# A change to a kernel

A Trainium2 kernel in raw Bass. Each change is traced through the code before it is run; then its result is given, and at the end why.

## The inputs

From the reference program:

~~~python
kernel_name = 'mk_perceiver_d1_seqx_r8_3b9205'
~~~

The reference program's inputs, by name, type and shape:

~~~text
x: float32 [32, 64, 512]
ctx_4096: float32 [32, 128, 512]
L0_xattn_Wq_d: float32 [512, 64]
L0_xattn_W_qk: float32 [64, 512]
L0_xattn_Wkv_d: float32 [512, 32]
L0_xattn_Wv_u: float32 [32, 512]
L0_attn_Wqkv: float32 [512, 384]
L0_attn_bqkv: float32 [384]
L0_attn_Wo: float32 [128, 512]
L0_attn_bo: float32 [512]
L0_ffn_weight: float32 [512, 512]
L0_ffn_hadamard: float32 [512, 512]
~~~

## The kernel

This version passes the check below. Parts that the changes do not touch are left out, as marked.

~~~python
from contextlib import ExitStack
import numpy as np
import concourse.bass as bass
from concourse import mybir
F32 = mybir.dt.float32
BF16 = mybir.dt.bfloat16
ALU = mybir.AluOpType
ACT = mybir.ActivationFunctionType
AX = mybir.AxisListType
P = 128
B, SQ, SKV, E = 32, 64, 128, 512
PAIRS = B // 2
EC = E // P
NH, LAT = 16, 32
LQ = E // 8
D2 = E // 4
EPS = 1e-5
ROUND = 1.5 * 2.0 ** 23
QMAX, QMIN, FLOOR = 7.0, -8.0, 1e-5
LOOP = (2, 6)
def perceiver_kernel(nc, x_rows, x_cols, ctx_cols, wq_d, w_qk, wkv_d, wv_u, wqkv, bqkv, wo, bo, weight, hadamard, out):
    with ExitStack() as ctx:
        def sb(name, shape, dt=F32):
            return ctx.enter_context(nc.sbuf_tensor(name, shape, dt))
        def sem(name):
            return ctx.enter_context(nc.semaphore(name))
        wq_raw = sb("wq_raw", [P, EC, LQ])
        wq_c = sb("wq_c", [P, EC, LQ])
        wkv_s = sb("wkv_s", [P, EC, LAT])
# ... lines 30 to 49 left out
        ident = sb("ident", [P, P])
        ident_b = sb("ident_b", [P, P], BF16)
# ... lines 52 to 56 left out
        ct = sb("ct", [P, 2, EC, 2 * SKV])
# ... lines 58 to 62 left out
        lat = sb("lat", [P, P + 2 * SKV])
        q_t = sb("q_t", [P, 2, 2, EC, SQ])
        ckv = sb("ckv", [P, 2, 2 * SKV])
        ckv_k = sb("ckv_k", [P, 2, LAT])
# ... lines 67 to 84 left out
        v2 = sb("v2", [P, P])
        mx2 = sb("mx2", [P, 1])
        nmx2 = sb("nmx2", [P, 1])
        p2 = sb("p2", [P, P])
        sum2 = sb("sum2", [P, 1])
        rsum2 = sb("rsum2", [P, 1])
        p2t = sb("p2t", [P, P])
        o2t = sb("o2t", [P, P])
        x3 = sb("x3", [P, 2, E])
# ... lines 94 to 98 left out
        x3t = sb("x3t", [P, EC, P])
# ... lines 100 to 104 left out
        qi = sb("qi", [P, E], BF16)
        qi_t = sb("qi_t", [P, EC, P], BF16)
        prod = sb("prod", [P, E])
        res = sb("res", [P, 2, E])
        ps = ctx.enter_context(nc.psum_tensor("ps", [P, 8, 512], F32))
        B1, B2, B3, B4 = 4, 5, 6, 7
        def alone(i):
            return isinstance(i, int) and i <= 0
        def query_bank(i):
            return B2 if isinstance(i, int) and i == 0 else 0
        qit_bank = ps[:, B4, :].bitcast(BF16)[:, 0:E]
        ld_w = {k: sem("ld_" + k) for k in ("wq", "wkv", "wqk", "wv", "wqkv", "b", "wo", "w", "had")}
        ld_xt = [sem(f"ld_xt{i}") for i in range(2)]
        ld_ct = [sem(f"ld_ct{i}") for i in range(2)]
# ... lines 119 to 128 left out
        made = {k: sem("made_" + k) for k in (
            "lat", "qt", "ckv", "ckvk", "s", "pt", "u", "xo", "x2t", "qk", "v", "s2", "p2t", "o2t", "wo", "x3t", "had", "qit", "int")}
        read = {k: sem("read_" + k) for k in (
            "lat", "qt", "ckv", "ckvk", "pt", "u", "xo", "x2t", "qk", "v", "p2t", "o2t", "wo", "x3t", "had", "qit", "int")}
        done = {k: sem("done_" + k) for k in (
            "stat1", "mv1", "aux1", "qk_scale", "mx", "nmx", "exp", "sum", "rsum", "xm", "stat2", "mv2", "aux2", "rstd2",
            "x2n", "x2b", "mx2", "nmx2", "exp2", "rsum2", "stat3", "mv3", "aux3", "rstd3", "floor3", "amax", "step", "qinv",
            "qi", "qscale", "res")}
        def after(eng, s, pair, per=1):
            if isinstance(pair, int) and pair < 0:
                return
            eng.wait_ge(s, (pair + 1) * per)
        def pipeline(body):
            def at(i):
                body(i, i // 2, i % 2, 0 <= i + 1 < PAIRS, 0 <= i < PAIRS, 0 <= i - 1 < PAIRS, 0 <= i - 2 < PAIRS)
            for i in range(-1, 2 * LOOP[0]):
                at(i)
            return at
        def looped(eng, body):
            at = pipeline(body)
            with eng.Fori(*LOOP) as j:
                body(j * 2, j, 0, True, True, True, True)
                body(j * 2 + 1, j, 1, True, True, True, True)
            for i in range(2 * LOOP[1], PAIRS + 2):
                at(i)
        block = ctx.enter_context(nc.Block())
        @block.sync
        def _(sp):
            def load_queries(pair, par):
                sp.dma_start(xt[:, par], x_cols[bass.ds(pair, 1)].rearrange("o p c t -> (o p) c t")).then_inc(ld_xt[par], 16)
            def load_context(pair, par):
                sp.dma_start(ct[:, par], ctx_cols[bass.ds(pair, 1)].rearrange("o p c t -> (o p) c t")).then_inc(ld_ct[par], 16)
            def load_rows(pair, par):
                after(sp, read["xo"], pair - 2)
                sp.dma_start(xr[:, par], x_rows[bass.ds(pair, 1)].rearrange("o p e -> (o p) e")).then_inc(ld_xr[par], 16)
            def store(pair, par):
                after(sp, done["res"], pair)
                sp.dma_start(out[bass.ds(pair, 1)].rearrange("o p e -> (o p) e"), res[:, par]).then_inc(res_free[par], 16)
            sp.dma_start(wq_raw[:], wq_d.rearrange("(c p) n -> p c n", p=P)).then_inc(ld_w["wq"], 16)
            sp.dma_start(wkv_s[:], wkv_d.rearrange("(c p) n -> p c n", p=P)).then_inc(ld_w["wkv"], 16)
            load_queries(0, 0)
            load_context(0, 0)
            for r in range(2):
                sp.dma_start(wqk2[64 * r:64 * r + 64, :], w_qk).then_inc(ld_w["wqk"], 16)
            load_rows(0, 0)
            load_queries(1, 1)
            load_context(1, 1)
            for s in range(3):
                sp.dma_start(b_qkv[:, s:s + 1], bqkv.rearrange("(s p o) -> s p o", p=P, o=1)[s]).then_inc(ld_w["b"], 16)
            sp.dma_start(bo_row[:], bo.rearrange("(o n) -> o n", o=1).to_broadcast([P, E])).then_inc(ld_w["b"], 16)
            sp.dma_start(w_rows[:], weight.rearrange("(c p) n -> p c n", p=P)).then_inc(ld_w["w"], 16)
            sp.dma_start(wo_s[:], wo).then_inc(ld_w["wo"], 16)
            sp.wait_ge(zero_wv, 1)
            for r in range(4):
                sp.dma_start(wv_bd[32 * r:32 * r + 32, :, 32 * r:32 * r + 32],
                             wv_u.rearrange("l (c r d) -> l c r d", c=EC, r=4)[:, :, r, :]).then_inc(ld_w["wv"], 16)
            load_rows(1, 1)
            sp.dma_start(had_s[:], hadamard.rearrange("(c p) n -> p c n", p=P)).then_inc(ld_w["had"], 16)
            sp.dma_start(wqkv_s[:], wqkv.rearrange("(c p) n -> p c n", p=P)).then_inc(ld_w["wqkv"], 16)
            sp.wait_ge(made["lat"], 1)
            load_queries(2, 0)
            load_context(2, 0)
            def body(i, k, par, front, cross, self_, quant):
                pre = isinstance(i, int)
                if not pre or 3 <= i < PAIRS + 3:
                    store(i - 3, 1 - par)
                if not pre or 0 <= i < PAIRS - 3:
                    after(sp, made["lat"], i + 1)
                    if pre and i == 0:
                        load_queries(i + 3, 1)
                    elif par == 1:
                        load_queries(i + 3, 0)
                        if not pre or i + 4 < PAIRS:
                            load_queries(i + 4, 1)
                    load_context(i + 3, 1 - par)
                if not pre or 1 <= i < PAIRS - 1:
                    load_rows(i + 1, 1 - par)
            looped(sp, body)
            for h in range(2):
                sp.wait_ge(half_res, h + 1)
                cols = slice(h * E // 2, (h + 1) * E // 2)
                sp.dma_start(out[PAIRS - 1][:, cols], res[:, (PAIRS - 1) % 2, cols]).then_inc(last_stored, 16)
            sp.wait_ge(last_stored, 32)
            for par in range(2):
                sp.wait_ge(res_free[par], 16 * (1 + PAIRS // 2 - par))
        @block.gpsimd
        def _(pool):
            nc.gpsimd.memset(mean_w[:], 1.0 / E).then_inc(consts_set, 1)
            nc.gpsimd.memset(power[:], -0.5).then_inc(consts_set, 1)
            nc.gpsimd.memset(ident[:], 0.0).then_inc(ident_set, 1)
            nc.gpsimd.memset(ident_b[:], 0.0).then_inc(ident_set, 1)
            nc.gpsimd.memset(p2[:], 0.0).then_inc(consts_set, 1)
            pool.wait_ge(ident_set, 2)
            for m in (ident, ident_b):
                nc.gpsimd.affine_select(out=m[:], in_=m[:], compare_op=ALU.not_equal, fill=1.0, base=0,
                                        pattern=[[-1, P]], channel_multiplier=1).then_inc(ident_set, 1)
            nc.gpsimd.memset(wv_bd[:], 0.0).then_inc(zero_wv, 1)
            pool.wait_ge(consts_set, 3)
            for par in range(2):
                nc.gpsimd.memset(res[:, par, 0:1], 0.0).then_inc(res_free[par], 16)
            def hadamard_centred():
                pool.wait_ge(hmean_read, 1)
                for c in range(EC):
                    nc.gpsimd.tensor_tensor(had_s[:, c], had_s[:, c], had_mean[:], ALU.subtract).then_inc(had_ready, 1)
            def body(i, k, par, front, cross, self_, quant):
                if self_:
                    after(pool, done["aux2"], i - 1)
                    after(pool, done["x2n"], i - 2)
                    after(pool, made["x2t"], i - 2)
                    nc.gpsimd.tensor_tensor(rstd2[:], aux2[:, 0:1], power[:], ALU.pow).then_inc(done["rstd2"], 1)
                    pool.wait_ge(consts_set, 3)
                    after(pool, done["rstd2"], i - 1)
                    nc.gpsimd.tensor_scalar(x2n[:], x2[:], aux2[:, 1:2], rstd2[:], ALU.add, ALU.mult)\
                        .then_inc(done["x2n"], 1)
                if quant:
                    after(pool, done["aux3"], i - 2)
                    after(pool, done["step"], i - 3)
                    nc.gpsimd.tensor_tensor(rstd3[:], aux3[:], power[:], ALU.pow).then_inc(done["rstd3"], 1)
                    pool.wait_ge(consts_set, 3)
                    after(pool, done["rstd3"], i - 2)
                    nc.gpsimd.tensor_scalar(floor3[:], aux3[:], rstd3[:], FLOOR, ALU.mult, ALU.mult)\
                        .then_inc(done["floor3"], 1)
                if self_:
                    if isinstance(i, int) and i == 1:
                        pool.wait_ge(const_ready, 1)
                    after(pool, read["wo"], i - 2)
                    nc.gpsimd.tensor_tensor(x2b[:], x2[:], const_row[:], ALU.add).then_inc(done["x2b"], 1)
                if isinstance(i, int) and i == 1:
                    hadamard_centred()
                if front:
                    after(pool, done["aux1"], i + 1)
                    nc.gpsimd.tensor_tensor(qk_scale[:], aux1[:], power[:], ALU.pow).then_inc(done["qk_scale"], 1)
                if quant and not (isinstance(i, int) and i == PAIRS + 1):
                    after(pool, read["int"], i - 2)
                    pool.wait_ge(res_free[par], k * 16)
                    nc.gpsimd.tensor_tensor(res[:, par], prod[:], x3[:, par], ALU.add).then_inc(done["res"], 1)
            looped(pool, body)
        @block.scalar
        def _(act):
            def copy(dst, src):
                return nc.scalar.activation(dst, src, ACT.Copy)
            def body(i, k, par, front, cross, self_, quant):
                def exps(h0, h1):
                    for h in range(h0, h1):
                        last = nc.scalar.activation(prob[:, h, :], ps[:, h // 4, (h % 4) * P:(h % 4) * P + P], ACT.Exp,
                                                    bias=nmx[:, h:h + 1], scale=qk_scale[:])
                    return last
                def q_copy(slot, bank):
                    copy(q_t[:, slot], ps[:, bank, :].rearrange("p (c b q) -> p b c q", c=EC, b=2)).then_inc(read["qt"], 1)
                def pt_copy(r):
                    after(act, made["pt"], i * 4 + r)
                    copy(prob_t[:, r, :, :], ps[:, r, :].rearrange("p (c t) -> p c t", c=EC)).then_inc(read["pt"], 1)
                if cross:
                    after(act, done["nmx"], i * 2)
                    exps(0, 4)
                if quant:
                    after(act, made["x3t"], i - 2)
                    after(act, made["had"], i - 3)
                    copy(x3t[:], ps[:, B4, :].rearrange("p (c t) -> p c t", c=EC)).then_inc(read["x3t"], 1)
                if cross:
                    exps(4, 8).then_inc(done["exp"], 1)
                if front:
                    after(act, made["lat"], i + 1)
                    cols = slice(0 if alone(i) or par == 1 else P, P + 2 * SKV)
                    copy(lat[:, cols], ps[:, B2, cols]).then_inc(read["lat"], 1)
                if cross:
                    after(act, made["ckvk"], i)
                    after(act, made["u"], i - 1)
                    copy(ckv_k[:], ps[:, B3, 0:2 * P].rearrange("p (b l) -> p b l", b=2)[:, :, 0:LAT])\
                        .then_inc(read["ckvk"], 1)
                if cross:
                    after(act, done["nmx"], i * 2 + 1)
                    exps(8, 12)
                if self_:
                    after(act, made["x2t"], i - 1)
                    copy(x2t[:], ps[:, B2, :].rearrange("p (c t) -> p c t", c=EC)).then_inc(read["x2t"], 1)
                if cross:
                    exps(12, 16).then_inc(done["exp"], 1)
                    if isinstance(i, int) and i == 1:
                        act.wait_ge(hmean_made, 1)
                        copy(had_mean[:], ps[:, B4, :]).then_inc(hmean_read, 1)
                    pt_copy(0)
                    pt_copy(1)
                if self_:
                    after(act, made["qk"], i - 1)
                    if isinstance(i, int) and i == 1:
                        act.wait_ge(ld_w["b"], 64)
                    nc.scalar.activation(q2[:], ps[:, B1, 0:P], ACT.Identity, bias=b_qkv[:, 0:1])
                    nc.scalar.activation(k2[:], ps[:, B1, P:2 * P], ACT.Identity, bias=b_qkv[:, 1:2])\
                        .then_inc(read["qk"], 1)
                    after(act, made["v"], i - 1)
                    copy(v2[:], ps[:, B2, 0:P]).then_inc(read["v"], 1)
                if front and par == 1 and not alone(i):
                    act.wait_ge(made["qt"], k + 3)
                    q_copy(0, 0)
                if cross:
# ... lines 325 to 331 left out
                if self_:
                    after(act, done["nmx2"], i - 1)
                    after(act, done["rsum2"], i - 2)
                    for bb in range(2):
                        h = slice(64 * bb, 64 * bb + 64)
                        nc.scalar.activation(p2[h, h], ps[h, B3, 0:SQ], ACT.Exp, bias=nmx2[h, :], scale=float(D2) ** -0.5,
                                             accum_out=sum2[h, :]).then_inc(done["exp2"], 1)
                if front:
                    after(act, made["ckv"], i + 1)
                    copy(ckv[:, 1 - par], ps[:, B1, 0:2 * SKV]).then_inc(read["ckv"], 1)
                if self_:
                    after(act, made["p2t"], i - 1)
                    copy(p2t[:], ps[:, B3, 0:P]).then_inc(read["p2t"], 1)
                if isinstance(i, int) and i == 1:
                    act.wait_ge(row_made, 1)
                    copy(scale_row[:], ps[:, B4, :]).then_inc(row_read, 1)
                if cross:
                    after(act, made["u"], i)
                    after(act, made["xo"], i - 1)
                    copy(u_t[:], ps[:, B2, :].rearrange("p (c t) -> p c t", c=EC)).then_inc(read["u"], 1)
                if isinstance(i, int) and i == 0:
                    for half, bank in ((0, B4), (1, B3)):
                        act.wait_ge(ternt_made, half + 1)
                        copy(tern_t[:, 2 * half:2 * half + 2, :],
                             ps[:, bank, :].bitcast(BF16).rearrange("p (c o) -> p c o", c=2)).then_inc(ternt_read, 1)
                if self_:
                    after(act, made["o2t"], i - 1)
                    after(act, made["wo"], i - 2)
                    copy(o2t[:], ps[:, B3, 0:P]).then_inc(read["o2t"], 1)
            looped(act, body)
        @block.vector
        def _(dve):
            V = nc.vector
            dve.wait_ge(mean_made, 1)
            dve.wait_ge(ld_w["wq"], 16)
            V.tensor_tensor(wq_c[:], wq_raw[:], ps[:, B4, 0:LQ].unsqueeze(1).to_broadcast([P, EC, LQ]),
                            ALU.subtract).then_inc(wq_ready, 1)
            dve.wait_ge(ident_set, 4)
            V.tensor_reduce(fold[:], ident[:].rearrange("p (r l) -> p l r", r=4), AX.X, ALU.add).then_inc(fold_made, 1)
            dve.wait_ge(fold_made, 1)
            V.tensor_copy(fold4[:], fold[:].unsqueeze(1).to_broadcast([P, 4, LAT])).then_inc(fold_made, 1)
            def ternary():
                dve.wait_ge(ld_w["w"], 16)
                V.tensor_reduce(w_abs[:], w_rows[:], AX.X, ALU.add, apply_absolute_value=True).then_inc(wabs_done, 1)
                dve.wait_ge(wabs_done, 1)
                V.tensor_scalar(w_scale[:], w_abs[:], 1.0 / E, FLOOR, ALU.mult, ALU.max).then_inc(wscale_done, 1)
                dve.wait_ge(wscale_done, 1)
                V.tensor_scalar(w_half[:], w_scale[:], 0.5, None, ALU.mult)
                V.tensor_scalar(w_nhalf[:], w_scale[:], -0.5, None, ALU.mult).then_inc(whalf_done, 1)
                V.tensor_copy(w_wide[:], w_scale[:].unsqueeze(2).to_broadcast([P, EC, P])).then_inc(wide_done, 1)
                dve.wait_ge(whalf_done, 1)
                for c in range(EC):
                    if c:
                        dve.wait_ge(tern_done, c)
                    V.tensor_scalar(w_neg[:], w_rows[:, c, :], w_nhalf[:, c:c + 1], None, ALU.is_lt).then_inc(neg_done, 1)
                    dve.wait_ge(neg_done, c + 1)
                    V.scalar_tensor_tensor(tern[:, c, :], w_rows[:, c, :], w_half[:, c:c + 1], w_neg[:], ALU.is_gt,
                                           ALU.subtract).then_inc(tern_done, 1)
            def body(i, k, par, front, cross, self_, quant):
                def largest(pair, half):
                    h = slice(8 * half, 8 * half + 8)
                    V.tensor_reduce(mx[:, h], ps[:, 2 * half:2 * half + 2, :].rearrange("p r (c k) -> p (r c) k", c=EC),
                                    AX.X, ALU.max).then_inc(done["mx"], 1)
                    after(dve, done["qk_scale"], pair)
                    dve.wait_ge(done["mx"], pair * 2 + 1 + half)
                    V.tensor_scalar(nmx[:, h], mx[:, h], qk_scale[:], -1.0, ALU.mult, ALU.mult).then_inc(done["nmx"], 1)
                def sums(half):
                    h = slice(8 * half, 8 * half + 8)
                    dve.wait_ge(done["exp"], i * 2 + 1 + half)
                    V.tensor_reduce(sum_a[:, h], prob[:, h, :], AX.X, ALU.add).then_inc(done["sum"], 1)
                if self_:
# ... lines 403 to 418 left out
                    V.tensor_scalar(aux2[:, 1:2], mv2[:, 0:1], -1.0, None, ALU.mult)
                    V.tensor_scalar(aux2[:, 0:1], mv2[:, 1:2], EPS, None, ALU.add).then_inc(done["aux2"], 1)
                if cross:
                    largest(i, 1)
                if isinstance(i, int) and i == 0:
# ... lines 424 to 426 left out
                    dve.wait_ge(cb_made, 1)
                    V.tensor_tensor(const_row[:], ps[:, B4, :], bo_row[:], ALU.add).then_inc(const_ready, 1)
                if quant:
                    after(dve, read["wo"], i - 2)
                    V.bn_stats(stat3[:], x3[:, par]).then_inc(done["stat3"], 1)
                    dve.wait_ge(ld_w["wq"], 16)
                    after(dve, done["stat3"], i - 2)
                    V.bn_aggr(mv3[:], stat3[:]).then_inc(done["mv3"], 1)
                    after(dve, done["mv3"], i - 2)
                    after(dve, done["floor3"], i - 3)
                    V.tensor_scalar(aux3[:], mv3[:, 1:2], EPS, None, ALU.add).then_inc(done["aux3"], 1)
                    after(dve, made["had"], i - 2)
                    V.tensor_reduce(amax[:], ps[:, B4, :], AX.X, ALU.max, apply_absolute_value=True)\
# ... lines 440 to 447 left out
                    after(dve, done["qinv"], i - 2)
                    V.tensor_scalar(z[:], ps[:, B4, :], qinv[:], ROUND, ALU.mult, ALU.add).then_inc(read["had"], 1)
                    after(dve, read["had"], i - 2)
                    V.tensor_scalar(qi[:], z[:], ROUND, QMAX, ALU.subtract, ALU.min).then_inc(done["qi"], 1)
                if cross:
                    after(dve, done["rsum"], i - 1)
                    sums(0)
                    sums(1)
                if quant:
                    after(dve, made["qit"], i - 2)
                    V.tensor_scalar(qi_t[:], qit_bank.rearrange("p (c t) -> p c t", c=EC), QMIN, None, ALU.max)\
                        .then_inc(read["qit"], 1)
                if self_:
                    after(dve, made["s2"], i - 1)
                    V.tensor_reduce(mx2[:], ps[:, B3, 0:SQ], AX.X, ALU.max).then_inc(done["mx2"], 1)
                    after(dve, done["mx2"], i - 1)
                    V.tensor_scalar(nmx2[:], mx2[:], -float(D2) ** -0.5, None, ALU.mult).then_inc(done["nmx2"], 1)
                if front:
                    dve.wait_ge(ld_xr[1 - par], (k + par + 1) * 16)
                    after(dve, made["lat"], i + 1)
                    V.bn_stats(stat1[:], xr[:, 1 - par]).then_inc(done["stat1"], 1)
                    dve.wait_ge(ld_w["wq"], 16)
                    after(dve, done["stat1"], i + 1)
                    V.bn_aggr(mv1[:], stat1[:]).then_inc(done["mv1"], 1)
                    after(dve, done["mv1"], i + 1)
                    after(dve, done["qk_scale"], i)
                    V.tensor_scalar(aux1[:], mv1[:, 1:2], EPS, float(LAT), ALU.add, ALU.mult).then_inc(done["aux1"], 1)
                if cross:
                    after(dve, done["sum"], i, 2)
                    after(dve, done["xm"], i - 1)
                    V.reciprocal(rsum[:], sum_a[:].rearrange("p (r c) -> p c r", r=4)).then_inc(done["rsum"], 1)
                if self_:
                    after(dve, done["exp2"], i - 1, 2)
                    after(dve, read["wo"], i - 2)
                    V.reciprocal(rsum2[:], sum2[:]).then_inc(done["rsum2"], 1)
                if quant:
                    after(dve, read["int"], i - 3)
                    V.tensor_scalar(qscale[:], step_raw[:], rstd3[:], None, ALU.mult).then_inc(done["qscale"], 1)
                    if not (isinstance(i, int) and i == PAIRS + 1):
                        after(dve, made["int"], i - 2)
                    after(dve, done["qscale"], i - 2)
                    after(dve, done["res"], i - 3)
                    if isinstance(i, int) and i == 2:
                        dve.wait_ge(row_read, 1)
                    if isinstance(i, int) and i == PAIRS + 1:
                        for h in range(2):
# ... lines 494 to 498 left out
                            dve.wait_ge(half_prod, h + 1)
                            V.tensor_tensor(res[:, par, cols], prod[:, cols], x3[:, par, cols], ALU.add)\
                                .then_inc(half_res, 1)
                    else:
                        V.scalar_tensor_tensor(prod[:], ps[:, B4, :], qscale[:], scale_row[:], ALU.mult, ALU.mult)\
                            .then_inc(read["int"], 1)
                if front:
                    after(dve, made["s"], i + 1)
                    largest(i + 1, 0)
                if self_:
                    after(dve, made["wo"], i - 1)
                    after(dve, done["rsum2"], i - 1)
                    after(dve, done["x2b"], i - 1)
                    after(dve, done["res"], i - 3)
                    V.scalar_tensor_tensor(x3[:, 1 - par], ps[:, B3, :], rsum2[:], x2b[:], ALU.mult, ALU.add)\
                        .then_inc(read["wo"], 1)
            looped(dve, body)
        @block.tensor
        def _(pe):
            def keep_busy(count, bank):
                for _ in range(count):
                    pe.matmul(ps[:, bank, 0:P], mean_w[:], mean_w[:], start=True, stop=True)
# ... lines 521 to 529 left out
            def wide_bias():
                pe.wait_ge(bvw_done, 1)
                pe.wait_ge(ld_w["wo"], 16)
                pe.matmul(ps[:, B4, :], bv_wide[:], wo_s[:], start=True, stop=True).then_inc(cb_made, 1)
            def wide_scale():
                pe.wait_ge(wide_done, 1)
                pe.wait_ge(hmean_read, 1)
                for o in range(EC):
                    mm = pe.matmul(ps[:, B4, o * P:(o + 1) * P], w_wide[:, o, :], ident[:], start=True, stop=True)
                mm.then_inc(row_made, 1)
            def hadamard_mean():
                pe.wait_ge(ld_w["had"], 16)
                pe.wait_ge(ternt_read, 1)
                for c in range(EC):
                    mm = pe.matmul(ps[:, B4, :], mean_w[:], had_s[:, c, :], start=(c == 0), stop=(c == EC - 1))
                mm.then_inc(hmean_made, 1)
            def ternary_transposed(half, bank):
                pe.wait_ge(tern_done, EC)
                if half == 0:
                    pe.wait_ge(const_ready, 1)
                else:
                    pe.wait_ge(read["ckvk"], 1)
                for c in range(2):
                    for o in range(EC):
                        col = (EC * c + o) * P
                        mm = pe.transpose(ps[:, bank, :].bitcast(BF16)[:, col:col + P],
                                          tern[:, o, (2 * half + c) * P:(2 * half + c + 1) * P], ident_b[:])
                mm.then_inc(ternt_made, 1)
            def body(i, k, par, front, cross, self_, quant):
                first = isinstance(i, int)
                def transposed(r):
                    if r % 2 == 0:
                        pe.wait_ge(done["exp"], i * 2 + r // 2 + 1)
                    for c in range(EC):
                        mm = pe.transpose(ps[:, r, c * P:(c + 1) * P], prob[:, 4 * r + c, :], ident[:])
                    mm.then_inc(made["pt"], 1)
                if self_:
                    after(pe, read["u"], i - 1)
                    if first and i == 1:
                        pe.wait_ge(ld_w["wv"], 64)
                    for c in range(EC):
                        mm = pe.matmul(ps[:, B1, c * P:(c + 1) * P], u_t[:, c, :], wv_bd[:, c, :], start=True, stop=True)
                    mm.then_inc(made["xo"], 1)
                if front and alone(i):
                    pe.wait_ge(ld_xt[1 - par], 16)
                    for h in range(2):
                        for t in range(2):
                            c = 2 * t + h
                            pe.matmul(ps[64 * t:64 * t + 64, B2, 0:P], wq_c[:, c, :], xt[:, 1 - par, c, :],
                                      start=(h == 0), stop=(h == 1))
                elif front and par == 1:
                    for t in range(2):
                        pe.wait_ge(ld_xt[t], (k + 2) * 16)
                    for c in range(EC):
                        for t in range(2):
                            pe.matmul(ps[64 * t:64 * t + 64, B2, 0:P], wq_c[:, c, :], xt[:, t, c, :],
                                      start=(c == 0), stop=(c == EC - 1))
                if quant:
                    if first and i == PAIRS + 1:
                        keep_busy(3, 0)
                    after(pe, read["wo"], i - 2)
                    after(pe, read["int"], i - 3)
                    if first and i == 2:
                        pe.wait_ge(row_read, 1)
                    for c in range(EC):
                        mm = pe.transpose(ps[:, B4, c * P:(c + 1) * P], x3[:, par, c * P:(c + 1) * P], ident[:])
                    mm.then_inc(made["x3t"], 1)
                if front:
                    pe.wait_ge(ld_ct[1 - par], (k + par + 1) * 16)
                    if first and i == -1:
                        pe.wait_ge(ld_w["wkv"], 16)
                    for c in range(EC):
                        mm = pe.matmul(ps[32 * c:32 * c + 32, B2, P:P + 2 * SKV], wkv_s[:, c, :], ct[:, 1 - par, c, :],
                                       start=True, stop=True)
                    mm.then_inc(made["lat"], 1)
                if cross:
                    after(pe, read["ckv"], i)
                    if quant:
                        after(pe, read["wo"], i - 2)
                    if first and i == 1:
                        pe.wait_ge(ternt_read, 2)
                    for bb in range(2):
                        mm = pe.transpose(ps[:, B3, bb * P:(bb + 1) * P], ckv[:, par, bb * SKV:(bb + 1) * SKV], ident[:])
                    mm.then_inc(made["ckvk"], 1)
                if first and i == 1:
                    hadamard_mean()
                if quant:
                    if first and i >= PAIRS:
                        keep_busy(2, 0)
                    after(pe, read["x3t"], i - 2)
                    if first and i == 2:
                        pe.wait_ge(had_ready, EC)
                    for c in range(EC):
                        mm = pe.matmul(ps[:, B4, :], x3t[:, c, :], had_s[:, c, :], start=(c == 0), stop=(c == EC - 1))
                    mm.then_inc(made["had"], 1)
                if self_:
                    after(pe, done["x2n"], i - 1)
                    if front:
                        after(pe, read["lat"], i + 1)
                    for c in range(EC):
                        mm = pe.transpose(ps[:, B2, c * P:(c + 1) * P], x2n[:, c * P:(c + 1) * P], ident[:])
                    mm.then_inc(made["x2t"], 1)
                def scores(half):
                    for c in (2 * half, 2 * half + 1):
                        for r in range(4):
                            g = slice(32 * r, 32 * r + 32)
                            for bb in range(2):
                                mm = pe.matmul(ps[64 * bb:64 * bb + 64, r, c * P:(c + 1) * P], q_t[g, 1 - par, bb, c, :],
                                               ckv[g, 1 - par, bb * SKV:(bb + 1) * SKV], start=True, stop=True)
                    return mm
                def projected():
                    if first and i == -1:
                        pe.wait_ge(ld_w["wqk"], 32)
                        pe.wait_ge(fold_made, 2)
                    if alone(i):
                        for c in range(EC):
                            mm = pe.matmul(ps[:, query_bank(i), c * P:(c + 1) * P], wqk2[:, c * P:(c + 1) * P], lat[:, 0:P],
                                           start=True, stop=True)
                        mm.then_inc(made["qt"], 1)
                    pe.matmul(ps[:, B1, 0:2 * SKV], fold4[:].rearrange("p r l -> p (r l)"), lat[:, P:P + 2 * SKV],
                              start=True, stop=True).then_inc(made["ckv"], 1)
                if cross:
                    if first and i == 0:
                        keep_busy(10, B1)
                    transposed(0)
                    transposed(1)
                if first and i == 0:
                    after(pe, read["lat"], i + 1)
                    projected()
                    wide_bias()
# ... lines 660 to 674 left out
                if front and par == 1 and not alone(i):
                    pe.wait_ge(read["pt"], i * 4 + 2)
                    for c in range(EC):
                        for t in range(2):
                            g = slice(64 * t, 64 * t + 64)
                            mm = pe.matmul(ps[:, t, c * P:(c + 1) * P], wqk2[g, c * P:(c + 1) * P], lat[g, 0:P],
                                           start=True, stop=True)
                    mm.then_inc(made["qt"], 1)
                if quant:
                    if first and i == PAIRS + 1:
                        keep_busy(10, 0)
                    after(pe, done["qi"], i - 2)
                    for c in range(EC):
                        mm = pe.transpose(qit_bank[:, c * P:(c + 1) * P], qi[:, c * P:(c + 1) * P], ident_b[:])
                    mm.then_inc(made["qit"], 1)
                if cross:
                    transposed(2)
                    transposed(3)
                if first and i == 0:
                    keep_busy(4, B3)
                if first and i == 1:
                    wide_scale()
                if self_:
                    if first and i == PAIRS:
                        keep_busy(2, 0)
                    after(pe, read["qk"], i - 1)
                    if cross:
                        after(pe, read["ckvk"], i)
                    for bb in range(2):
                        h = slice(64 * bb, 64 * bb + 64)
                        mm = pe.matmul(ps[h, B3, 0:SQ], q2[:, h], k2[:, h], start=True, stop=True)
                    mm.then_inc(made["s2"], 1)
                    if first and i == PAIRS:
                        keep_busy(5, 0)
                if front and not (first and i == 0):
                    if first and i == -1:
                        keep_busy(1, 0)
                    after(pe, read["lat"], i + 1)
                    projected()
                    if first and i == -1:
                        keep_busy(2, B3)
                if cross:
                    pe.wait_ge(read["pt"], i * 4 + 4)
                    after(pe, read["ckvk"], i)
                    if first and i == 0:
                        pe.wait_ge(read["qt"], 2)
                    if self_:
                        after(pe, read["v"], i - 1)
                    for bb in range(2):
                        for r in range(4):
                            mm = pe.matmul(ps[32 * r:32 * r + 32, B2, :].rearrange("p (c t) -> p c t", c=EC)
                                           [:, :, 64 * bb:64 * bb + 64],
                                           ckv_k[:, bb, :],
                                           prob_t[:, r, :, 64 * bb:64 * bb + 64], start=True, stop=True)
                    mm.then_inc(made["u"], 1)
                if quant:
                    if first and i == PAIRS + 1:
                        keep_busy(2, 0)
                    after(pe, read["qit"], i - 2)
                    if first and i == PAIRS + 1:
                        for h in range(2):
                            for c in range(EC):
                                mm = pe.matmul(ps[:, B4 - h, 0:E // 2], qi_t[:, c, :],
                                               tern_t[:, c, h * E // 2:(h + 1) * E // 2], start=(c == 0), stop=(c == EC - 1))
                            mm.then_inc(half_int, 1)
                    else:
                        for c in range(EC):
                            mm = pe.matmul(ps[:, B4, :], qi_t[:, c, :], tern_t[:, c, :], start=(c == 0), stop=(c == EC - 1))
                        mm.then_inc(made["int"], 1)
                if self_:
                    after(pe, done["exp2"], i - 1, 2)
                    pe.transpose(ps[:, B3, 0:P], p2[:], ident[:]).then_inc(made["p2t"], 1)
                if front:
                    if alone(i):
                        after(pe, read["qt"], i + 1)
                    elif par == 1:
                        pe.wait_ge(read["qt"], 2 * k + 4)
                    after(pe, read["ckv"], i + 1)
                    if cross:
                        pe.wait_ge(read["pt"], i * 4 + 4)
                    scores(0)
                if self_:
                    after(pe, read["p2t"], i - 1)
                    after(pe, read["v"], i - 1)
                    pe.matmul(ps[:, B3, 0:P], v2[:], p2t[:], start=True, stop=True).then_inc(made["o2t"], 1)
                if front:
                    scores(1).then_inc(made["s"], 1)
                if first and i == 0:
                    ternary_transposed(0, B4)
                    ternary_transposed(1, B3)
                if self_:
                    if first and i == PAIRS:
                        keep_busy(1, 0)
                    after(pe, read["o2t"], i - 1)
                    pe.matmul(ps[:, B3, :], o2t[:], wo_s[:], start=True, stop=True).then_inc(made["wo"], 1)
            looped(pe, body)
def kernel(x, ctx_4096, L0_xattn_Wq_d, L0_xattn_W_qk, L0_xattn_Wkv_d, L0_xattn_Wv_u, L0_attn_Wqkv, L0_attn_bqkv,
# ... lines 772 to 785 left out
    for name, a in named:
        a = np.ascontiguousarray(a)
        arrays[name] = a
        args.append(nc.dram_tensor(name, a.shape, mybir.dt.from_np(a.dtype), kind="ExternalInput").ap())
    args.append(nc.dram_tensor("y", (PAIRS, P, E), F32, kind="ExternalOutput").ap())
# ... lines 791 to 794 left out
~~~

## The check

Each version is built for the chip and then run in the instruction-level simulator with its race detector on. The run must end, and the outputs must be finite and agree with the reference within bounds. A version can fail by a data race, a semaphore race, a deadlock, NaN or inf, wrong values, a read of memory that it has not written, or a refusal by the build. The simulator fills memory that was never written with NaN and refuses most reads of bytes that still belong to an earlier tile. The race detector takes semaphore waits and drains, with what follows from them, as order. Queue order serves between TensorE's matmuls and transposes, except in the row-tile case below; on another engine it does not order a compute instruction's write after an earlier compute instruction's read, whatever the distance. It also counts as data races, when nothing orders them, two engines on one PSUM bank and 32-partition quadrant, reads included; two matmuls from different row tiles of one tiling mode into one bank and quadrant; and two Pool instructions in which different Q7 cores both read or both write the same 16 partitions, the cores being counted from each operand's start partition. A wait on an engine's compute instruction covers its earlier compute instructions. Most reads of SBUF or PSUM bytes last written under another tensor's name are refused, padding included.

## Change 1, to the kernel above

~~~diff
--- before.py
+++ after.py
@@ -280,30 +280,25 @@
                     copy(prob_t[:, r, :, :], ps[:, r, :].rearrange("p (c t) -> p c t", c=EC)).then_inc(read["pt"], 1)
                 if cross:
                     after(act, done["nmx"], i * 2)
-                    exps(0, 4)
+                    exps(0, 6)
                 if quant:
                     after(act, made["x3t"], i - 2)
                     after(act, made["had"], i - 3)
-                    copy(x3t[:], ps[:, B4, :].rearrange("p (c t) -> p c t", c=EC)).then_inc(read["x3t"], 1)
-                if cross:
-                    exps(4, 8).then_inc(done["exp"], 1)
+                    copy(x3t[:], ps[:, B3, :].rearrange("p (c t) -> p c t", c=EC)).then_inc(read["x3t"], 1)
+                if cross:
+                    exps(6, 8).then_inc(done["exp"], 1)
                 if front:
                     after(act, made["lat"], i + 1)
                     cols = slice(0 if alone(i) or par == 1 else P, P + 2 * SKV)
                     copy(lat[:, cols], ps[:, B2, cols]).then_inc(read["lat"], 1)
                 if cross:
-                    after(act, made["ckvk"], i)
-                    after(act, made["u"], i - 1)
-                    copy(ckv_k[:], ps[:, B3, 0:2 * P].rearrange("p (b l) -> p b l", b=2)[:, :, 0:LAT])\
-                        .then_inc(read["ckvk"], 1)
-                if cross:
                     after(act, done["nmx"], i * 2 + 1)
-                    exps(8, 12)
+                    exps(8, 11)
                 if self_:
                     after(act, made["x2t"], i - 1)
                     copy(x2t[:], ps[:, B2, :].rearrange("p (c t) -> p c t", c=EC)).then_inc(read["x2t"], 1)
                 if cross:
-                    exps(12, 16).then_inc(done["exp"], 1)
+                    exps(11, 16).then_inc(done["exp"], 1)
                     if isinstance(i, int) and i == 1:
                         act.wait_ge(hmean_made, 1)
                         copy(had_mean[:], ps[:, B4, :]).then_inc(hmean_read, 1)
@@ -358,6 +353,10 @@
                     after(act, made["o2t"], i - 1)
                     after(act, made["wo"], i - 2)
                     copy(o2t[:], ps[:, B3, 0:P]).then_inc(read["o2t"], 1)
+                if front:
+                    after(act, made["ckvk"], i + 1)
+                    copy(ckv_k[:], ps[:, B1, 0:2 * P].rearrange("p (b l) -> p b l", b=2)[:, :, 0:LAT])\
+                        .then_inc(read["ckvk"], 1)
             looped(act, body)
         @block.vector
         def _(dve):
@@ -453,15 +452,15 @@
                     after(dve, done["rsum"], i - 1)
                     sums(0)
                     sums(1)
-                if quant:
-                    after(dve, made["qit"], i - 2)
-                    V.tensor_scalar(qi_t[:], qit_bank.rearrange("p (c t) -> p c t", c=EC), QMIN, None, ALU.max)\
-                        .then_inc(read["qit"], 1)
                 if self_:
                     after(dve, made["s2"], i - 1)
                     V.tensor_reduce(mx2[:], ps[:, B3, 0:SQ], AX.X, ALU.max).then_inc(done["mx2"], 1)
                     after(dve, done["mx2"], i - 1)
                     V.tensor_scalar(nmx2[:], mx2[:], -float(D2) ** -0.5, None, ALU.mult).then_inc(done["nmx2"], 1)
+                if quant:
+                    after(dve, made["qit"], i - 2)
+                    V.tensor_scalar(qi_t[:], qit_bank.rearrange("p (c t) -> p c t", c=EC), QMIN, None, ALU.max)\
+                        .then_inc(read["qit"], 1)
                 if front:
                     dve.wait_ge(ld_xr[1 - par], (k + par + 1) * 16)
                     after(dve, made["lat"], i + 1)
@@ -483,6 +482,10 @@
                 if quant:
                     after(dve, read["int"], i - 3)
                     V.tensor_scalar(qscale[:], step_raw[:], rstd3[:], None, ALU.mult).then_inc(done["qscale"], 1)
+                if front:
+                    after(dve, made["s"], i + 1)
+                    largest(i + 1, 0)
+                if quant:
                     if not (isinstance(i, int) and i == PAIRS + 1):
                         after(dve, made["int"], i - 2)
                     after(dve, done["qscale"], i - 2)
@@ -502,9 +505,6 @@
                     else:
                         V.scalar_tensor_tensor(prod[:], ps[:, B4, :], qscale[:], scale_row[:], ALU.mult, ALU.mult)\
                             .then_inc(read["int"], 1)
-                if front:
-                    after(dve, made["s"], i + 1)
-                    largest(i + 1, 0)
                 if self_:
                     after(dve, made["wo"], i - 1)
                     after(dve, done["rsum2"], i - 1)
@@ -547,8 +547,6 @@
                 pe.wait_ge(tern_done, EC)
                 if half == 0:
                     pe.wait_ge(const_ready, 1)
-                else:
-                    pe.wait_ge(read["ckvk"], 1)
                 for c in range(2):
                     for o in range(EC):
                         col = (EC * c + o) * P
@@ -565,11 +563,20 @@
                     mm.then_inc(made["pt"], 1)
                 if self_:
                     after(pe, read["u"], i - 1)
+                    if cross:
+                        after(pe, read["ckvk"], i)
                     if first and i == 1:
                         pe.wait_ge(ld_w["wv"], 64)
                     for c in range(EC):
                         mm = pe.matmul(ps[:, B1, c * P:(c + 1) * P], u_t[:, c, :], wv_bd[:, c, :], start=True, stop=True)
                     mm.then_inc(made["xo"], 1)
+                if quant:
+                    if first and i == PAIRS + 1:
+                        keep_busy(3, 0)
+                    after(pe, read["wo"], i - 2)
+                    for c in range(EC):
+                        mm = pe.transpose(ps[:, B3, c * P:(c + 1) * P], x3[:, par, c * P:(c + 1) * P], ident[:])
+                    mm.then_inc(made["x3t"], 1)
                 if front and alone(i):
                     pe.wait_ge(ld_xt[1 - par], 16)
                     for h in range(2):
@@ -584,40 +591,23 @@
                         for t in range(2):
                             pe.matmul(ps[64 * t:64 * t + 64, B2, 0:P], wq_c[:, c, :], xt[:, t, c, :],
                                       start=(c == 0), stop=(c == EC - 1))
-                if quant:
-                    if first and i == PAIRS + 1:
-                        keep_busy(3, 0)
-                    after(pe, read["wo"], i - 2)
+                if front:
+                    pe.wait_ge(ld_ct[1 - par], (k + par + 1) * 16)
+                    if first and i == -1:
+                        pe.wait_ge(ld_w["wkv"], 16)
+                    for c in range(EC):
+                        mm = pe.matmul(ps[32 * c:32 * c + 32, B2, P:P + 2 * SKV], wkv_s[:, c, :], ct[:, 1 - par, c, :],
+                                       start=True, stop=True)
+                    mm.then_inc(made["lat"], 1)
+                if first and i == 1:
+                    hadamard_mean()
+                if quant:
+                    if first and i >= PAIRS:
+                        keep_busy(2, 0)
+                    after(pe, read["x3t"], i - 2)
                     after(pe, read["int"], i - 3)
                     if first and i == 2:
                         pe.wait_ge(row_read, 1)
-                    for c in range(EC):
-                        mm = pe.transpose(ps[:, B4, c * P:(c + 1) * P], x3[:, par, c * P:(c + 1) * P], ident[:])
-                    mm.then_inc(made["x3t"], 1)
-                if front:
-                    pe.wait_ge(ld_ct[1 - par], (k + par + 1) * 16)
-                    if first and i == -1:
-                        pe.wait_ge(ld_w["wkv"], 16)
-                    for c in range(EC):
-                        mm = pe.matmul(ps[32 * c:32 * c + 32, B2, P:P + 2 * SKV], wkv_s[:, c, :], ct[:, 1 - par, c, :],
-                                       start=True, stop=True)
-                    mm.then_inc(made["lat"], 1)
-                if cross:
-                    after(pe, read["ckv"], i)
-                    if quant:
-                        after(pe, read["wo"], i - 2)
-                    if first and i == 1:
-                        pe.wait_ge(ternt_read, 2)
-                    for bb in range(2):
-                        mm = pe.transpose(ps[:, B3, bb * P:(bb + 1) * P], ckv[:, par, bb * SKV:(bb + 1) * SKV], ident[:])
-                    mm.then_inc(made["ckvk"], 1)
-                if first and i == 1:
-                    hadamard_mean()
-                if quant:
-                    if first and i >= PAIRS:
-                        keep_busy(2, 0)
-                    after(pe, read["x3t"], i - 2)
-                    if first and i == 2:
                         pe.wait_ge(had_ready, EC)
                     for c in range(EC):
                         mm = pe.matmul(ps[:, B4, :], x3t[:, c, :], had_s[:, c, :], start=(c == 0), stop=(c == EC - 1))
@@ -629,14 +619,6 @@
                     for c in range(EC):
                         mm = pe.transpose(ps[:, B2, c * P:(c + 1) * P], x2n[:, c * P:(c + 1) * P], ident[:])
                     mm.then_inc(made["x2t"], 1)
-                def scores(half):
-                    for c in (2 * half, 2 * half + 1):
-                        for r in range(4):
-                            g = slice(32 * r, 32 * r + 32)
-                            for bb in range(2):
-                                mm = pe.matmul(ps[64 * bb:64 * bb + 64, r, c * P:(c + 1) * P], q_t[g, 1 - par, bb, c, :],
-                                               ckv[g, 1 - par, bb * SKV:(bb + 1) * SKV], start=True, stop=True)
-                    return mm
                 def projected():
                     if first and i == -1:
                         pe.wait_ge(ld_w["wqk"], 32)
@@ -680,13 +662,6 @@
                             mm = pe.matmul(ps[:, t, c * P:(c + 1) * P], wqk2[g, c * P:(c + 1) * P], lat[g, 0:P],
                                            start=True, stop=True)
                     mm.then_inc(made["qt"], 1)
-                if quant:
-                    if first and i == PAIRS + 1:
-                        keep_busy(10, 0)
-                    after(pe, done["qi"], i - 2)
-                    for c in range(EC):
-                        mm = pe.transpose(qit_bank[:, c * P:(c + 1) * P], qi[:, c * P:(c + 1) * P], ident_b[:])
-                    mm.then_inc(made["qit"], 1)
                 if cross:
                     transposed(2)
                     transposed(3)
@@ -698,14 +673,21 @@
                     if first and i == PAIRS:
                         keep_busy(2, 0)
                     after(pe, read["qk"], i - 1)
-                    if cross:
-                        after(pe, read["ckvk"], i)
+                    if first and i == 1:
+                        pe.wait_ge(ternt_read, 2)
                     for bb in range(2):
                         h = slice(64 * bb, 64 * bb + 64)
                         mm = pe.matmul(ps[h, B3, 0:SQ], q2[:, h], k2[:, h], start=True, stop=True)
                     mm.then_inc(made["s2"], 1)
                     if first and i == PAIRS:
                         keep_busy(5, 0)
+                if quant:
+                    if first and i == PAIRS + 1:
+                        keep_busy(10, 0)
+                    after(pe, done["qi"], i - 2)
+                    for c in range(EC):
+                        mm = pe.transpose(qit_bank[:, c * P:(c + 1) * P], qi[:, c * P:(c + 1) * P], ident_b[:])
+                    mm.then_inc(made["qit"], 1)
                 if front and not (first and i == 0):
                     if first and i == -1:
                         keep_busy(1, 0)
@@ -727,6 +709,32 @@
                                            ckv_k[:, bb, :],
                                            prob_t[:, r, :, 64 * bb:64 * bb + 64], start=True, stop=True)
                     mm.then_inc(made["u"], 1)
+                if self_:
+                    after(pe, done["exp2"], i - 1, 2)
+                    pe.transpose(ps[:, B3, 0:P], p2[:], ident[:]).then_inc(made["p2t"], 1)
+                if front:
+                    if alone(i):
+                        after(pe, read["qt"], i + 1)
+                    elif par == 1:
+                        pe.wait_ge(read["qt"], 2 * k + 4)
+                    after(pe, read["ckv"], i + 1)
+                    if cross:
+                        pe.wait_ge(read["pt"], i * 4 + 4)
+                    for c in range(EC):
+                        for r in range(4):
+                            g = slice(32 * r, 32 * r + 32)
+                            for bb in range(2):
+                                mm = pe.matmul(ps[64 * bb:64 * bb + 64, r, c * P:(c + 1) * P], q_t[g, 1 - par, bb, c, :],
+                                               ckv[g, 1 - par, bb * SKV:(bb + 1) * SKV], start=True, stop=True)
+                    mm.then_inc(made["s"], 1)
+                if self_:
+                    after(pe, read["p2t"], i - 1)
+                    after(pe, read["v"], i - 1)
+                    pe.matmul(ps[:, B3, 0:P], v2[:], p2t[:], start=True, stop=True).then_inc(made["o2t"], 1)
+                if front:
+                    for bb in range(2):
+                        mm = pe.transpose(ps[:, B1, bb * P:(bb + 1) * P], ckv[:, 1 - par, bb * SKV:(bb + 1) * SKV], ident[:])
+                    mm.then_inc(made["ckvk"], 1)
                 if quant:
                     if first and i == PAIRS + 1:
                         keep_busy(2, 0)
@@ -741,24 +749,6 @@
                         for c in range(EC):
                             mm = pe.matmul(ps[:, B4, :], qi_t[:, c, :], tern_t[:, c, :], start=(c == 0), stop=(c == EC - 1))
                         mm.then_inc(made["int"], 1)
-                if self_:
-                    after(pe, done["exp2"], i - 1, 2)
-                    pe.transpose(ps[:, B3, 0:P], p2[:], ident[:]).then_inc(made["p2t"], 1)
-                if front:
-                    if alone(i):
-                        after(pe, read["qt"], i + 1)
-                    elif par == 1:
-                        pe.wait_ge(read["qt"], 2 * k + 4)
-                    after(pe, read["ckv"], i + 1)
-                    if cross:
-                        pe.wait_ge(read["pt"], i * 4 + 4)
-                    scores(0)
-                if self_:
-                    after(pe, read["p2t"], i - 1)
-                    after(pe, read["v"], i - 1)
-                    pe.matmul(ps[:, B3, 0:P], v2[:], p2t[:], start=True, stop=True).then_inc(made["o2t"], 1)
-                if front:
-                    scores(1).then_inc(made["s"], 1)
                 if first and i == 0:
                     ternary_transposed(0, B4)
                     ternary_transposed(1, B3)
~~~

### Trace

1. The hunks, in order.
- ACT: exps split 0-6/6-8 and 8-11/11-16; the x3t copy reads B3, not B4; the ckv_k copy leaves the middle of the body.
- ACT: the ckv_k copy is added last under `front`, reads B1, waits `made["ckvk"]` i+1; `after(act, made["u"], i - 1)` goes.
- DVE: the qi_t clamp moves after mx2/nmx2.
- DVE: `largest(i + 1, 0)` moves ahead of the prod step (two hunks).
- PE: `ternary_transposed(1, B3)` loses `wait_ge(read["ckvk"], 1)`.
- PE: xo waits `read["ckvk"]` i; the x3t transposes go to B3 after xo.
- PE: the `read["int"]` and `row_read` waits move to the had matmuls; the old ckvk transposes go, with their `read["ckv"]`, `read["wo"]`, `ternt_read` waits.
- PE: `scores` removed; qit transposes move after s2; s2 swaps `read["ckvk"]` for `ternt_read >= 2` at i=1.
- PE: p2t, all scores, o2t, new ckvk transposes (B1, `ckv[:, 1 - par]`) precede the int matmuls.

2. Counts. `made["ckvk"]` now rises once per front trip, i=-1..14, reaching i+2, and `after(act, ..., i + 1)` waits for i+2. PE's `after(pe, read["ckvk"], i)` needs i+1, given by ACT trip i-1: u at i=0 needs 1 (trip -1), u at i=15 needs 16 (trip 14). Both exps halves still increment `done["exp"]` once.

3. B1, new ckvk transposes in trip i. Has ACT finished with the ckv result in B1? `after(pe, read["ckv"], i + 1)` stands before the scores and the transposes follow on PE. That wait covers the earlier q2/k2 reads of B1 and also orders the SBUF read of `ckv[:, 1 - par]`, the slot written that trip. The DVE read of xo in B1 and the qk matmul lie in left-out lines. `aux2`, through `done["x2n"]` i-1 awaited by PE before x2t, covers DVE's earlier self_ block.

4. B1, next writer. For i=1..15, xo waits `read["ckvk"]` i. At i=16 cross is false, trip 15 has no ckvk, and u of trip 15 already waited for 16. At i=0 there is no xo; `keep_busy(10, B1)` writes `ps[:, B1, 0:P]`, the very columns ACT copies at the end of trip -1. What precedes it on PE in trip 0?
- `ld_xt[1] >= 16`, query matmuls into B2.
- `ld_ct[1] >= 16`, lat matmuls.
- quant, self_ false; `hadamard_mean` is i=1 only. The old `after(pe, read["ckv"], i)` is gone.
No lines are left out between these and `keep_busy(10, B1)`.
The last ACT waits PE holds are from trip -1: `read["qt"] >= 1` and `read["ckv"] >= 1`. The ckv copy stands before the new ckv_k copy in ACT's program, so neither covers it. The SP loads of xt[1] and ct[1] are issued in the prologue before any wait on a compute engine. The first wait that would cover the copy, `done["exp"] >= 1` in `transposed(0)`, comes after the keep_busy; `read["ckvk"]` at u comes later still.

5. Following it through. ACT waits `made["ckvk"] >= 1`, then reads B1 columns 0:32 and 128:160. PE, unblocked, runs its B2 matmuls and ten matmuls into B1 0:128 on all 128 partitions. No semaphore chain orders the ACT read against these writes in either direction. The Trainium skill, PSUM — Partial Sum Buffer, states that two engines on one bank and quadrant collide whatever the columns, and that guarding must be by semaphore. This is a data race, present on every schedule. In the passing version B1 was last read by the ckv copy, which `read["ckv"] >= 1` covered.

6. ckv_k overwrite. With `made["u"]` dropped, is u's read of ckv_k in trip i done? ACT waits `made["ckvk"]` i+1, incremented by a transpose that follows the u matmuls on PE, and a wait on an engine's compute instruction covers its earlier compute instructions. ACT's own u_t copy also waits `made["u"]` i earlier in the trip. Closed.

7. B3, x3t transposes. Previous user: the wo matmul of trip i-1, read by DVE; `after(pe, read["wo"], i - 2)` needs i-1, which trip i-1 gives (trip 1 gives 1 for i=2). Next writer: s2, behind `after(pe, read["x3t"], i - 2)` at had. At i=17, `half_int` writes `B4 - 1` = B3, also behind that wait. At i=1, s2 waits `ternt_read >= 2`, and `read["wo"]` does not apply yet.

8. B3 at i=0. `ternary_transposed(1, B3)` no longer follows an ACT read of B3, since the copy moved to B1. Earlier B3 users are `keep_busy(2, B3)` and `keep_busy(4, B3)`, full-array PE writes kept in queue order. The q_copy banks partly sit in left-out lines 325-331.

9. B4. With x3t gone, the first write per quant trip is had, behind `read["int"]` i-3 and, at i=2, `row_read >= 1`. qit waits `done["qi"]`, after the z read; int waits `read["qit"]`. Each stage is handed on by a wait.

10. Score banks 0-3. All scores now run in one group after `read["pt"] >= 4i+4` and `read["qt"]`. Banks 2-3 (old half 1 columns, same banks 0-3) were last read on DVE by `largest(i, 1)`, which ACT's `done["nmx"]` wait precedes through to the pt copies. `largest(i + 1, 0)` rewrites nmx 0:8 after `made["s"]`, itself behind `read["pt"]`, which covers the exps. exps(0, 6) reads banks 0-1 after nmx of half 0; DVE then reads banks 2-3 only.

11. Deadlock. DVE's s2 wait now precedes its qit wait, matching PE's s2-then-qit order; s2 needs `read["qk"]` from ACT, not `done["qi"]`. DVE waits `made["s"]` then `made["int"]`, matching PE. ACT's x3t copy needs `made["x3t"]`, behind xo, which needs trip i-1's last ACT copy; `done["nmx"]` 2i comes from DVE trip i-1. At i=0 ACT's tern_t copies wait `ternt_made` before its ckv_k copy, and PE's ternary step no longer waits on `read["ckvk"]`, so no cycle forms.

12. Weighing. Counts, banks B3 and B4 and the wait order hold. The fault is step 5: `keep_busy(10, B1)` in trip 0 against the ckv_k copy from B1 at the end of ACT's trip -1. It is unordered on every schedule and comes in the prologue, before any corrupted value could reach an output. The forecast is a data race on PSUM bank B1.

Verdict before the run: it fails with a data race (chance of passing: 4 in 100).

### Result

The version failed with a data race.

~~~text
PsumBankConflict: PSUM bank conflict (core 0): Activation READ(ps) and the earlier PE WRITE(ps) both use PSUM bank 4, partitions 0-31, and nothing orders them: the earlier instruction is PE instruction #69 and engine Activation is only synchronized with PE instructions through #59.
Prior Instruction I-2022 :  PE Matmult out=[dt.float32@ps_set+2048:[[4096, 128], [1, 128]]] in=[dt.float32@mean_w_set:[[128, 128], [1, 128]], dt.float32@mean_w_set:[[128, 128], [1, 128]]] start_tensor_calc=True stop_tensor_calc=True tile_size=(128, 128) tile_position=(0, 0) 
Current Instruction I-444 : ACT Activation wait:S[made_ckvk]>=1 out=[dt.float32@ckv_k_set:[[64, 128], [1, 64]]] in=[dt.float32@ps_set+2048:[[4096, 128], [128, 2], [1, 32]], 0, 1, 0] func=ActivationFunctionType.Copy  update:S[read_ckvk]++1
~~~

## Trying a fix

Step 5 found this fault: the PE write #69 to bank 4 is one of `keep_busy(10, B1)`, and I-444 is the trip -1 ckv_k copy, ordered after PE only through #59. PE needs `read["ckvk"] >= 1` before the filler; later B1 writers already have cover through `done["exp"]` or their own wait.

~~~diff
--- before.py
+++ after.py
@@ -633,4 +633,5 @@
                 if cross:
                     if first and i == 0:
+                        after(pe, read["ckvk"], i)
                         keep_busy(10, B1)
                     transposed(0)
~~~

At i=0 the new wait asks for one `read["ckvk"]`, which ACT gives at the end of trip -1 from a transpose PE has already issued, so it closes the conflict without a cycle and changes no count. In trips 1 to 15 the xo matmuls hold the same kind of wait. The remaining risk is a second fault behind this early one, in the moved B3 and B4 work or against left-out lines; the recount found none. Chance of passing: 88 in 100.

The patched version passed the check.

The pass confirms that the wait ahead of `keep_busy(10, B1)` removes the reported race and builds no deadlock; the patched version was not run on a chip. It cures the fault: the filler now comes after the `ckv_k` copy. It gives up the overlap of that copy with the ten filler matmuls, in trip 0 alone. The later `after(pe, read["ckvk"], i)` before u is redundant in trip 0 with or without it, behind `done["exp"] >= 1`. The printed lines show no other place to mend.

## Why change 1 failed

The rule is in the message and in the Trainium skill, PSUM — Partial Sum Buffer: two engines on one bank and quadrant need a semaphore between them.

The original kernel has the same `keep_busy(10, B1)`; there ACT's last read of `B1` was the `ckv` copy, covered by `after(pe, read["ckv"], i + 1)`.

A chip is exposed too (not run): an overlap raises `PSUM_COLLISION`, and a late copy takes filler from columns 0:32 into `ckv_k`.

The trace in hindsight. The forecast was right. Steps 4 and 5 decided it, naming the pair the message names. Step 4 is false in "the very columns ACT copies": the filler writes 0:128, the copy reads 0:32 and 128:160, so 32 columns overlap. Step 10 is false in "`largest(i, 1)`, which ACT's `done["nmx"]` wait precedes": the wait follows it, needing 2i+2, which `largest(i, 1)` supplies. Steps 3 and 8 rested on left-out lines (the xo read and qk matmul; a `q_copy` bank); the patched version's pass settles both for the checker. No second fault was named, and none showed.

To carry over. When a PSUM result and its evacuating copy move to another bank and across a trip boundary, list the next accesses to that bank by other engines in every kind of trip, with the prologue and its warm-up matmuls included, and find the wait, direct or through a chain, that places each after the copy.
